# A change to a kernel

A Trainium2 kernel in Tile for eight cores. Each change is traced through the code before it is run; then its result is given, and at the end why.

## The inputs

From the reference program:

~~~python
kernel_name = 'mk_xattn_ffn_d1_seqx_r2_02179f'
~~~

The reference program's inputs, by name, type and shape, before any split over the cores:

~~~text
x: bfloat16 [32, 512, 512]
ctx_1024: bfloat16 [32, 512, 512]
L0_xattn_Wq: bfloat16 [512, 512]
L0_xattn_bq: bfloat16 [512]
L0_xattn_Wk: bfloat16 [512, 512]
L0_xattn_bk: bfloat16 [512]
L0_xattn_Wv: bfloat16 [512, 512]
L0_xattn_bv: bfloat16 [512]
L0_ffn_W: bfloat16 [512, 512]
L0_ffn_b: bfloat16 [512]
L0_ffn_lora_down: bfloat16 [4, 100]
L0_ffn_lora_up: bfloat16 [50, 4]
L0_ffn_down_aux: bfloat16 [100, 512]
L0_ffn_up_aux: bfloat16 [512, 50]
~~~

## The kernel

This version passes the check below.

~~~python
from concourse import mybir
from concourse.bass import MemoryType
from concourse.libnrt import PhysicalAddress, logical_to_physical_core_id
from concourse.masks import make_identity
from concourse.replica_groups import get_dma_mask_from_physical
P = 128
D = 512
T = 4
R = 8
C = D // R
NB = 4
EPS = 1e-5
BF = mybir.dt.bfloat16
F32 = mybir.dt.float32
ALU = mybir.AluOpType
ACTF = mybir.ActivationFunctionType
AX = mybir.AxisListType.X
GROUP = [list(range(8))]
def input_shard_spec():
    every = ("core_a", "core_b", "hbm")
    return {
        "x": (every, None, None),
        "ctx_1024": (every, None, None),
        "L0_xattn_Wk": (None, every),
        "L0_ffn_W": (every, None),
        "L0_ffn_up_aux": (every, None),
    }
def kernel(tc, ins, outs):
    nc = tc.nc
    x, ctx = ins["x"], ins["ctx_1024"]
    V, S, PE, G = nc.vector, nc.scalar, nc.tensor, nc.gpsimd
    outv = outs[0].rearrange("(r b) (t p) d -> b t p r d", b=NB, p=P)
    def tiled(ap):
        return ap.rearrange("(t p) d -> p t d", p=P)
    with (
        tc.sbuf_pool(name="const", bufs=1) as cst,
        tc.tile_pool(name="dr", bufs=1, space=MemoryType.DRAM) as dr,
        tc.sbuf_pool(name="work", bufs=2) as wk,
        tc.sbuf_pool(name="small", bufs=8) as sm,
        tc.psum_pool(name="mm", bufs=6) as pmm,
        tc.psum_pool(name="tp", bufs=2) as ptp,
    ):
        recv_d = dr.tile([2, 7, P, T * D], BF, name="recv_d")
        recv = cst.tile([P, 7, 2, T * D], BF, name="recv")
        xs = [cst.tile([P, T, D], BF, name=f"x{b}") for b in range(NB)]
        xb = [cst.tile([P, T, D], BF, name=f"xb{b}") for b in range(NB)]
        cs = [wk.tile([P, T, D], BF, name="cs") for b in range(NB)]
        wq = cst.tile([P, T, D], BF, name="wq")
        wks = cst.tile([P, T, C], BF, name="wks")
        wvT = cst.tile([P, T, D], BF, name="wvT")
        wvn = cst.tile([P, T, D], BF, name="wvn")
        m_sb = cst.tile([P, T, D], BF, name="m_sb")
        wfs = cst.tile([C, D], BF, name="wfs")
        wcs = cst.tile([C, D], BF, name="wcs")
        m_own = cst.tile([P, T * C + 2], BF, name="m_own")
        m_all = cst.tile([P, R, T * C + 2], BF, name="m_all")
        wf_own = cst.tile([P, T * C], BF, name="wf_own")
        wf_all = cst.tile([P, R, T * C], BF, name="wf_all")
        ident = cst.tile([P, P], BF, name="ident")
        bv_bc = cst.tile([P, D], BF, name="bv_bc")
        b_bc = cst.tile([P, D], BF, name="b_bc")
        bq_c = cst.tile([P, T], BF, name="bq_c")
        c_col = cst.tile([P, T], F32, name="c_col")
        ldT = cst.tile([100, 4], BF, name="ldT")
        lup = cst.tile([50, 4], BF, name="lup")
        dax = cst.tile([100, D], BF, name="dax")
        uas = cst.tile([C, 50], BF, name="uas")
        uasT = cst.tile([50, C], BF, name="uasT")
        t1 = cst.tile([4, D], BF, name="t1")
        wsum = cst.tile([C, 1], F32, name="wsum")
        t1sum = cst.tile([4, 1], F32, name="t1sum")
        t2 = cst.tile([4, C], BF, name="t2")
        eps_c = cst.tile([P, 1], F32, name="eps_c")
        cold = cst.tile([P, D], BF, name="cold")
        junk = cst.tile([P, D], BF, name="junk")
        S.preload_act_table_set("natural_log_exp_and_others")
        V.memset(cold[:], 0.0)
        with nc.allow_non_contiguous_dma(reason="small"):
            nc.sync.dma_start(cs[0][:], tiled(ctx[0]))
            nc.sync.dma_start(wvn[:], tiled(ins["L0_xattn_Wv"]))
            nc.sync.dma_start(wks[:], tiled(ins["L0_xattn_Wk"]))
            nc.sync.dma_start(wq[:], tiled(ins["L0_xattn_Wq"]))
            nc.sync.dma_start(bq_c[:], ins["L0_xattn_bq"].rearrange("(t p) -> p t", p=P))
            nc.sync.dma_start(xs[0][:], tiled(x[0]))
            nc.sync.dma_start(ldT[:], ins["L0_ffn_lora_down"].rearrange("r d -> d r"))
        nc.sync.dma_start(lup[:], ins["L0_ffn_lora_up"][:])
        nc.sync.dma_start(uas[:], ins["L0_ffn_up_aux"][:])
        nc.sync.dma_start(dax[:], ins["L0_ffn_down_aux"][:])
        nc.sync.dma_start(wfs[:], ins["L0_ffn_W"][:])
        nc.sync.dma_start(bv_bc[:], ins["L0_xattn_bv"][:].partition_broadcast(P))
        nc.sync.dma_start(b_bc[:], ins["L0_ffn_b"][:].partition_broadcast(P))
        nc.sync.dma_start(cs[1][:], tiled(ctx[1]))
        nc.sync.dma_start(xs[1][:], tiled(x[1]))
        for b in range(2, NB):
            nc.sync.dma_start(cs[b][:], tiled(ctx[b]))
            nc.sync.dma_start(xs[b][:], tiled(x[b]))
        V.memset(eps_c[:], EPS)
        make_identity(nc, ident[:])
        def land(b, s):
            return recv_d[b, s] if b < 2 else recv[:, s, b - 2, :]
        def prep_m():
            ps = pmm.tile([P, D], F32, name="mm")
            for dt in range(T):
                for e in range(T):
                    PE.matmul(ps[:, dt * C:(dt + 1) * C], wq[:, e, dt * P:(dt + 1) * P], wks[:, e, :], start=e == 0, stop=e == T - 1)
            S.copy(m_own[:, 0:T * C], ps[:, 0:T * C])
            pc = pmm.tile([P, D], F32, name="mm")
            for h in range(2):
                for e in range(T):
                    PE.matmul(pc[h * C:(h + 1) * C, 0:1], wks[:, e, :], bq_c[:, e:e + 1], start=e == 0, stop=e == T - 1)
            hi = m_own[:, T * C:T * C + 1]
            V.tensor_copy(hi, pc[:, 0:1])
            V.tensor_sub(m_own[:, T * C + 1:], pc[:, 0:1], hi)
        def warm(n):
            ps = pmm.tile([P, D], F32, name="mm")
            for _ in range(n):
                PE.matmul(ps[:], cold[:, 0:P], cold[:], start=True, stop=True)
        def f_center_in():
            S.activation(junk[0:C, :], wfs[:], ACTF.Copy, accum_out=wsum[:])
        def f_t1_pe():
            tp = ptp.tile([P, 2, T, P], BF, name="tp")
            PE.transpose(tp[0:50, 0, 0, 0:C], uas[:], ident[0:C, 0:C])
            ps = pmm.tile([P, D], F32, name="mm")
            PE.matmul(ps[0:4, :], ldT[:], dax[:], start=True, stop=True)
            return tp, ps
        def f_t1_act(tp, ps):
            S.copy(uasT[:], tp[0:50, 0, 0, 0:C])
            S.activation(t1[:], ps[0:4, :], ACTF.Copy, accum_out=t1sum[:])
        def f_t2():
            ps = pmm.tile([P, D], F32, name="mm")
            PE.matmul(ps[0:4, 0:C], lup[:], uasT[:], start=True, stop=True)
            S.copy(t2[:], ps[0:4, 0:C])
        def f_t1c():
            V.tensor_scalar(t1sum[:], t1sum[:], 1.0 / D, None, ALU.mult)
            V.tensor_scalar(t1[:], t1[:], t1sum[:], None, ALU.subtract)
            V.tensor_scalar(wsum[:], wsum[:], -1.0 / D, None, ALU.mult)
        def f_w():
            ps = pmm.tile([P, D], F32, name="mm")
            PE.matmul(ps[0:C, :], t2[:], t1[:], start=True, stop=True)
            V.scalar_tensor_tensor(wcs[:], ps[0:C, :], wsum[:], wfs[:], ALU.add, ALU.add)
        def f_wt():
            tp = ptp.tile([P, 2, T, P], BF, name="tp")
            for k in range(T):
                PE.transpose(tp[:, 0, k, 0:C], wcs[:, k * P:(k + 1) * P], ident[0:C, 0:C])
            S.copy(wf_own[:].rearrange("p (k c) -> p k c", k=T), tp[:, 0, :, 0:C])
        def gather(every, own):
            with tc.collective(replica_groups=GROUP, shared_outs=[every[:]], sems=1) as cc:
                cc.remote_dma_broadcast_einops(every[:], own[:], remote_sem=cc.sems[0], repeat="R p f -> S p R f")
                cc.wait_inc(cc.sems[0], 16, acquire=[every[:]])
        def unpack_m():
            for h in range(2):
                half = slice(h * C, (h + 1) * C)
                G.tensor_add(c_col[half, :], m_all[half, h::2, T * C], m_all[half, h::2, T * C + 1])
            for e in range(T):
                G.tensor_copy(
                    m_sb[:, e, :].rearrange("p (k r c) -> p k r c", k=T, r=2),
                    m_all[:, 2 * e:2 * e + 2, 0:T * C].rearrange("p r (k c) -> p k r c", k=T),
                )
        def add_bv(b):
            for t in range(T):
                G.tensor_add(xb[b][:, t, :], xs[b][:, t, :], bv_bc[:])
        def transpose_pair(dst, src, t0, eng, wide=False):
            if wide:
                tp = pmm.tile([P, D], F32, name="mm")[:].bitcast(BF).rearrange("p (j k n) -> p j k n", j=2, k=T)
            else:
                tp = ptp.tile([P, 2, T, P], BF, name="tp")[:]
            for j in range(2):
                for k in range(T):
                    PE.transpose(tp[:, j, k, :], src[:, t0 + j, k * P:(k + 1) * P], ident[:])
            o = dst[:, :, t0 * P:(t0 + 2) * P].rearrange("p k (j n) -> p j k n", j=2)
            if eng is V:
                V.tensor_copy(o, tp)
            else:
                S.copy(o, tp)
        def transpose_tile(dst, src, t):
            tp = ptp.tile([P, T, P], BF, name="tp")
            for k in range(T):
                PE.transpose(tp[:, k, :], src[:, t, k * P:(k + 1) * P], ident[:])
            S.copy(dst[:, :, t * P:(t + 1) * P], tp[:])
        def u_stat(b, t):
            if t == 0:
                st_b[b]["mv"] = sm.tile([P, T, 2], F32, name="mva")
            st = sm.tile([P, 6], F32, name="sta")
            V.bn_stats(st[:], xs[b][:, t, :])
            V.bn_aggr(st_b[b]["mv"][:, t, :], st[:])
        def u_stat_act_sum(b, t):
            mv = st_b[b]["mv"]
            S.activation(junk[:], xs[b][:, t, :], ACTF.Copy, accum_out=mv[:, t, 0:1])
        def u_stat_mean(b, t):
            mv = st_b[b]["mv"]
            nmean = st_b[b]["nm1"] = sm.tile([P, 1], F32, name="nm1", bufs=1)
            V.tensor_scalar(mv[:, t, 0:1], mv[:, t, 0:1], 1.0 / D, None, ALU.mult)
            V.tensor_scalar(nmean[:], mv[:, t, 0:1], -1.0, None, ALU.mult)
        def u_stat_act_sq(b, t):
            mv = st_b[b]["mv"]
            S.activation(junk[:], xs[b][:, t, :], ACTF.Square, bias=st_b[b]["nm1"][:], accum_out=mv[:, t, 1:2])
        def u_rstd(b, t0=0, t1=T, summed=False):
            if t0 == 0:
                st_b[b]["rstd"] = sm.tile([P, T], F32, name="rstda")
            rstd, var = st_b[b]["rstd"], st_b[b]["mv"][:, :, 1]
            if summed:
                S.activation(rstd[:, t0:t1 - 1], var[:, t0:t1 - 1], ACTF.Ln, bias=eps_c[:])
                S.activation(rstd[:, t1 - 1:t1], var[:, t1 - 1:t1], ACTF.Ln, bias=eps_c[:], scale=1.0 / D)
            else:
                S.activation(rstd[:, t0:t1], var[:, t0:t1], ACTF.Ln, bias=eps_c[:])
            S.activation(rstd[:, t0:t1], rstd[:, t0:t1], ACTF.Exp, scale=-0.5)
        def u_xn(b, t):
            if t == 0:
                st_b[b]["xn"] = wk.tile([P, T, D], BF, name="xn", bufs=1)
            d = st_b[b]
            V.tensor_scalar(d["xn"][:, t, :], xs[b][:, t, :], d["mv"][:, t, 0:1], d["rstd"][:, t:t + 1], ALU.subtract, ALU.mult)
        st_b = [dict() for _ in range(NB)]
        def u_ln(b):
            for t in range(T if b > 1 else 0):
                u_stat(b, t)
            u_rstd(b)
            for t in range(T):
                u_xn(b, t)
        def u_ct(b, t0, eng=None):
            if t0 == 0:
                st_b[b]["cT"] = wk.tile([P, T, D], BF, name="cT")
            transpose_pair(st_b[b]["cT"], cs[b], t0, eng or (S if t0 else V))
        def u_xt(b, t0, eng=None):
            if t0 == 0:
                st_b[b]["xT"] = wk.tile([P, T, D], BF, name="xT")
            transpose_pair(st_b[b]["xT"], st_b[b]["xn"], t0, eng or (S if t0 else V))
        def u_v(b, t):
            if t == 0:
                st_b[b]["v"] = wk.tile([P, T, D], BF, name="v", bufs=3)
            ps = mm4(st_b[b]["cT"], t, wvT)
            S.copy(st_b[b]["v"][:, t, :], ps[:])
        def u_q(b, e):
            if e == 0:
                st_b[b]["qT"] = wk.tile([P, T, D], BF, name="qT")
            ps = pmm.tile([P, D], F32, name="mm")
            for k in range(T):
                PE.matmul(ps[:], m_sb[:, e, k * P:(k + 1) * P], st_b[b]["xT"][:, k, :], start=k == 0, stop=k == T - 1)
            V.tensor_scalar(st_b[b]["qT"][:, e, :], ps[:], c_col[:, e:e + 1], None, ALU.add)
        def mm4(lhs, t, rhs):
            ps = pmm.tile([P, D], F32, name="mm")
            for k in range(T):
                PE.matmul(ps[:], lhs[:, k, t * P:(t + 1) * P], rhs[:, k, :], start=k == 0, stop=k == T - 1)
            return ps
        def u_s(b, t):
            d = st_b[b]
            if t == 0:
                for n in ("p", "pT", "x1", "x1T"):
                    d[n] = wk.tile([P, T, D], BF, name=n)
            ps = mm4(d["qT"], t, d["cT"])
            nm = sm.tile([P, 1], F32, name="nm")
            V.reduce_max(nm[:], ps[:], AX, negate=True)
            rs = sm.tile([P, 1], F32, name="rs")
            ri = d["ri", t] = sm.tile([P, 1], F32, name="ri")
            S.activation(d["p"][:, t, :], ps[:], ACTF.Exp, bias=nm[:], accum_out=rs[:])
            V.reciprocal(ri[:], rs[:])
        def u_pt(b, t):
            transpose_tile(st_b[b]["pT"], st_b[b]["p"], t)
        def u_av(b, t):
            d = st_b[b]
            ps = mm4(d["pT"], t, d["v"])
            x1 = d["x1"]
            sx = sm.tile([P, 1], F32, name="sx")
            V.scalar_tensor_tensor(x1[:, t, :], ps[:], d["ri", t][:], xb[b][:, t, :], ALU.mult, ALU.add, accum_out=sx[:])
            nmean = sm.tile([P, 1], F32, name="nmean")
            V.tensor_scalar(nmean[:], sx[:], -1.0 / D, None, ALU.mult)
            ss = sm.tile([P, 1], F32, name="ss")
            d["nmean", t], d["ss", t] = nmean, ss
        def u_x1t(b, t):
            d = st_b[b]
            transpose_tile(d["x1T"], d["x1"], t)
            ss = d["ss", t]
            S.activation(junk[:], d["x1"][:, t, :], ACTF.Square, bias=d["nmean", t][:], accum_out=ss[:])
            r2 = d["r2", t] = sm.tile([P, 1], F32, name="r2")
            S.activation(r2[:], ss[:], ACTF.Ln, bias=eps_c[:], scale=1.0 / D)
            S.activation(r2[:], r2[:], ACTF.Exp, scale=-0.5)
            x1b = d["x1b", t] = wk.tile([P, D], BF, name="x1b")
            V.tensor_add(x1b[:], d["x1"][:, t, :], b_bc[:])
        def u_ffn_last(b, t):
            d = st_b[b]
            for h in range(2):
                cols = slice(h * D // 2, (h + 1) * D // 2)
                ps = pmm.tile([P, D], F32, name="mm")
                for k in range(T):
                    PE.matmul(
                        ps[:, cols], d["x1T"][:, k, t * P:(t + 1) * P],
                        wf_all[:, h * R // 2:(h + 1) * R // 2, k * C:(k + 1) * C], start=k == 0, stop=k == T - 1,
                    )
                V.scalar_tensor_tensor(xb[b][:, t, cols], ps[:, cols], d["r2", t][:], d["x1b", t][:, cols], ALU.mult, ALU.add)
        def u_ffn(b, t):
            d = st_b[b]
            if b * T + t == NB * T - 1:
                return u_ffn_last(b, t)
            ps = pmm.tile([P, D], F32, name="mm")
            for k in range(T):
                PE.matmul(ps[:], d["x1T"][:, k, t * P:(t + 1) * P], wf_all[:, :, k * C:(k + 1) * C], start=k == 0, stop=k == T - 1)
            V.scalar_tensor_tensor(xb[b][:, t, :], ps[:], d["r2", t][:], d["x1b", t][:], ALU.mult, ALU.add)
        def go(f, j):
            if 0 <= j < NB * T:
                f(j // T, j % T)
        def slot(i, fill_a, fill_b):
            go(u_av, i)
            go(u_pt, i + 1)
            for f in fill_a:
                f()
            go(u_ffn, i - 1)
            go(u_s, i + 2)
            go(u_x1t, i)
            for f in fill_b:
                f()
        def front(b):
            if b >= NB:
                return [([], [])] * T
            return [
                ([lambda: u_ln(b), lambda: u_ct(b, 0)], [lambda: u_ct(b, 2), lambda: u_v(b, 0)]),
                ([lambda: u_v(b, 1), lambda: u_xt(b, 0)], [lambda: u_v(b, 2), lambda: u_xt(b, 2)]),
                ([lambda: u_v(b, 3), lambda: u_q(b, 0)], [lambda: u_q(b, 1)]),
                ([lambda: u_q(b, 2)], [lambda: u_q(b, 3)]),
            ]
        with tc.manual_schedule(engines={mybir.EngineType.PE, mybir.EngineType.DVE, mybir.EngineType.Activation, mybir.EngineType.Pool}):
            warm(7)
            u_ct(0, 0)
            u_ct(0, 2, V)
            transpose_pair(wvT, wvn, 0, V, True)
            transpose_pair(wvT, wvn, 2, V, True)
            warm(3)
            prep_m()
            gather(m_all, m_own)
            u_v(0, 0)
            u_stat(0, 0)
            u_stat_act_sum(0, 3)
            u_stat(0, 1)
            u_v(0, 1)
            tp_ps = f_t1_pe()
            u_stat_mean(0, 3)
            u_rstd(0, 0, 2)
            u_stat(0, 2)
            u_stat_act_sq(0, 3)
            u_xn(0, 0)
            u_xn(0, 1)
            u_rstd(0, 2, 4, True)
            f_t1_act(*tp_ps)
            u_xn(0, 2)
            u_xn(0, 3)
            u_v(0, 2)
            u_v(0, 3)
            u_xt(0, 0)
            f_t2()
            u_xt(0, 2, V)
            f_center_in()
            unpack_m()
            f_t1c()
            add_bv(0)
            for t in range(T):
                u_q(0, t)
                if t == 0:
                    f_w()
                if t == 1:
                    f_wt()
                    gather(wf_all, wf_own)
                u_stat(1, t)
            for b in range(1, NB):
                add_bv(b)
        fr = front(1)
        u_s(0, 0)
        for f in fr[0][0]:
            f()
        u_s(0, 1)
        for f in fr[0][1]:
            f()
        u_pt(0, 0)
        for f in fr[1][0] + fr[1][1]:
            f()
        for b in range(NB):
            nf = front(b + 2)
            for t in range(T):
                slot(b * T + t, *(fr[t + 2] if t < 2 else nf[t - 2]))
            fr = nf
        slot(NB * T, [], [])
        pieces = [(b, t, 0, D) for b in range(NB - 1) for t in range(T)]
        pieces += [(NB - 1, t, h, h + D // 2) for t in range(T) for h in (0, D // 2)]
        with tc.collective(replica_groups=GROUP, shared_outs=[recv[:], recv_d[:]], sems=len(pieces)) as cc:
            for arm in tc.SwitchCoreId([mybir.EngineType.Pool, mybir.EngineType.SP], n=128):
                lg = arm.logical
                r = lg % 8
                root = logical_to_physical_core_id(lg - r, arm.node_id_4)
                if r:
                    dst = PhysicalAddress.from_phys(root, node_id=arm.node_id_4)
                    mask = get_dma_mask_from_physical(int(arm) % 128, root)
                    mask = sum(1 << i for i in [i for i in range(16) if mask >> i & 1][:8])
                    for i, (b, t, lo, hi) in enumerate(pieces):
                        cc.remote_dma(
                            land(b, r - 1)[:, t * D + lo:t * D + hi], xb[b][:, t, lo:hi],
                            remote_sem=cc.sems[i], pid=dst.pnc, routing_id=dst.rid, dma_engine_mask=mask,
                        )
                else:
                    cc.wait_entry_barrier(synchronizes=[recv[:], recv_d[:]])
                    for i, (b, t, lo, hi) in enumerate(pieces):
                        nc.sync.dma_start(outv[b, t, :, 0, lo:hi], xb[b][:, t, lo:hi])
                        cols = slice(t * D + lo, t * D + hi)
                        got = recv_d[b][:, :, cols] if b < 2 else recv[:, :, b - 2, cols]
                        cc.wait_inc(cc.sems[i], 7 * 8, acquire=[got])
                        src = got.rearrange("s p d -> p s d") if b < 2 else got
                        nc.sync.dma_start(outv[b, t, :, 1:8, lo:hi], src)
~~~

## The check

Each version is built for the chip and then run in the instruction-level simulator with its race detector on. The run must end, and the outputs must be finite and agree with the reference within bounds. A version can fail by a data race, a semaphore race, a deadlock, NaN or inf, wrong values, a read of memory that it has not written, or a refusal by the build. The simulator fills memory that was never written with NaN and refuses most reads of bytes that still belong to an earlier tile. Tile gives a tile its slot at its first write; tiles of one tag take their slots in the order in which the code first writes them, while other ready work may be reordered; a deadlock over slots is found when the kernel is built.

## Change 1, to the kernel above

~~~diff
--- before.py
+++ after.py
@@ -78,10 +78,10 @@
         with nc.allow_non_contiguous_dma(reason="small"):
             nc.sync.dma_start(cs[0][:], tiled(ctx[0]))
             nc.sync.dma_start(wvn[:], tiled(ins["L0_xattn_Wv"]))
+            nc.sync.dma_start(xs[0][:], tiled(x[0]))
             nc.sync.dma_start(wks[:], tiled(ins["L0_xattn_Wk"]))
             nc.sync.dma_start(wq[:], tiled(ins["L0_xattn_Wq"]))
             nc.sync.dma_start(bq_c[:], ins["L0_xattn_bq"].rearrange("(t p) -> p t", p=P))
-            nc.sync.dma_start(xs[0][:], tiled(x[0]))
             nc.sync.dma_start(ldT[:], ins["L0_ffn_lora_down"].rearrange("r d -> d r"))
         nc.sync.dma_start(lup[:], ins["L0_ffn_lora_up"][:])
         nc.sync.dma_start(uas[:], ins["L0_ffn_up_aux"][:])
@@ -89,8 +89,6 @@
         nc.sync.dma_start(wfs[:], ins["L0_ffn_W"][:])
         nc.sync.dma_start(bv_bc[:], ins["L0_xattn_bv"][:].partition_broadcast(P))
         nc.sync.dma_start(b_bc[:], ins["L0_ffn_b"][:].partition_broadcast(P))
-        nc.sync.dma_start(cs[1][:], tiled(ctx[1]))
-        nc.sync.dma_start(xs[1][:], tiled(x[1]))
         for b in range(2, NB):
             nc.sync.dma_start(cs[b][:], tiled(ctx[b]))
             nc.sync.dma_start(xs[b][:], tiled(x[b]))
@@ -150,9 +148,9 @@
         def unpack_m():
             for h in range(2):
                 half = slice(h * C, (h + 1) * C)
-                G.tensor_add(c_col[half, :], m_all[half, h::2, T * C], m_all[half, h::2, T * C + 1])
+                V.tensor_add(c_col[half, :], m_all[half, h::2, T * C], m_all[half, h::2, T * C + 1])
             for e in range(T):
-                G.tensor_copy(
+                V.tensor_copy(
                     m_sb[:, e, :].rearrange("p (k r c) -> p k r c", k=T, r=2),
                     m_all[:, 2 * e:2 * e + 2, 0:T * C].rearrange("p r (k c) -> p k r c", k=T),
                 )
@@ -319,33 +317,35 @@
         with tc.manual_schedule(engines={mybir.EngineType.PE, mybir.EngineType.DVE, mybir.EngineType.Activation, mybir.EngineType.Pool}):
             warm(7)
             u_ct(0, 0)
-            u_ct(0, 2, V)
+            u_ct(0, 2)
             transpose_pair(wvT, wvn, 0, V, True)
             transpose_pair(wvT, wvn, 2, V, True)
             warm(3)
-            prep_m()
-            gather(m_all, m_own)
             u_v(0, 0)
             u_stat(0, 0)
             u_stat_act_sum(0, 3)
             u_stat(0, 1)
             u_v(0, 1)
-            tp_ps = f_t1_pe()
             u_stat_mean(0, 3)
             u_rstd(0, 0, 2)
             u_stat(0, 2)
             u_stat_act_sq(0, 3)
+            prep_m()
+            gather(m_all, m_own)
+            nc.scalar.dma_start(cs[1][:], tiled(ctx[1]))
             u_xn(0, 0)
             u_xn(0, 1)
             u_rstd(0, 2, 4, True)
-            f_t1_act(*tp_ps)
+            nc.scalar.dma_start(xs[1][:], tiled(x[1]))
+            u_v(0, 2)
             u_xn(0, 2)
             u_xn(0, 3)
-            u_v(0, 2)
+            u_xt(0, 0, V)
             u_v(0, 3)
-            u_xt(0, 0)
+            tp_ps = f_t1_pe()
+            u_xt(0, 2, V)
+            f_t1_act(*tp_ps)
             f_t2()
-            u_xt(0, 2, V)
             f_center_in()
             unpack_m()
             f_t1c()
@@ -376,8 +376,9 @@
                 slot(b * T + t, *(fr[t + 2] if t < 2 else nf[t - 2]))
             fr = nf
         slot(NB * T, [], [])
-        pieces = [(b, t, 0, D) for b in range(NB - 1) for t in range(T)]
-        pieces += [(NB - 1, t, h, h + D // 2) for t in range(T) for h in (0, D // 2)]
+        pieces = [(b, t, 2, 0, D) for b in range(NB - 1) for t in (0, 2)]
+        pieces[-1:] = [(NB - 2, t, 1, 0, D) for t in (2, 3)]
+        pieces += [(NB - 1, t, 1, h, h + D // 2) for t in range(T) for h in (0, D // 2)]
         with tc.collective(replica_groups=GROUP, shared_outs=[recv[:], recv_d[:]], sems=len(pieces)) as cc:
             for arm in tc.SwitchCoreId([mybir.EngineType.Pool, mybir.EngineType.SP], n=128):
                 lg = arm.logical
@@ -387,17 +388,20 @@
                     dst = PhysicalAddress.from_phys(root, node_id=arm.node_id_4)
                     mask = get_dma_mask_from_physical(int(arm) % 128, root)
                     mask = sum(1 << i for i in [i for i in range(16) if mask >> i & 1][:8])
-                    for i, (b, t, lo, hi) in enumerate(pieces):
+                    for i, (b, t, n, lo, hi) in enumerate(pieces):
                         cc.remote_dma(
-                            land(b, r - 1)[:, t * D + lo:t * D + hi], xb[b][:, t, lo:hi],
+                            land(b, r - 1)[:, t * D + lo:(t + n - 1) * D + hi], xb[b][:, t:t + n, lo:hi].rearrange("p t d -> p (t d)") if n > 1 else xb[b][:, t, lo:hi],
                             remote_sem=cc.sems[i], pid=dst.pnc, routing_id=dst.rid, dma_engine_mask=mask,
                         )
                 else:
                     cc.wait_entry_barrier(synchronizes=[recv[:], recv_d[:]])
-                    for i, (b, t, lo, hi) in enumerate(pieces):
-                        nc.sync.dma_start(outv[b, t, :, 0, lo:hi], xb[b][:, t, lo:hi])
-                        cols = slice(t * D + lo, t * D + hi)
+                    for i, (b, t, n, lo, hi) in enumerate(pieces):
+                        for j in range(t, t + n):
+                            nc.sync.dma_start(outv[b, j, :, 0, lo:hi], xb[b][:, j, lo:hi])
+                        cols = slice(t * D + lo, (t + n - 1) * D + hi)
                         got = recv_d[b][:, :, cols] if b < 2 else recv[:, :, b - 2, cols]
                         cc.wait_inc(cc.sems[i], 7 * 8, acquire=[got])
-                        src = got.rearrange("s p d -> p s d") if b < 2 else got
-                        nc.sync.dma_start(outv[b, t, :, 1:8, lo:hi], src)
+                        for j in range(n):
+                            part = got[:, :, j * D:j * D + hi - lo]
+                            src = part.rearrange("s p d -> p s d") if b < 2 else part
+                            nc.sync.dma_start(outv[b, t + j, :, 1:8, lo:hi], src)
~~~

### Trace

1. The diff, hunk by hunk.
   - Load hunk 1: the `xs[0]` load moves ahead of `wks`, `wq` and `bq_c` on the sync queue.
   - Load hunk 2: the sync loads of `cs[1]` and `xs[1]` are removed from before the loop `for b in range(2, NB)`. Tag `cs` in pool `wk` is touched.
   - `unpack_m`: five ops move from `G` to `V`. They read `m_all` and write `c_col` and `m_sb`.
   - Schedule block: `u_ct(0, 2)` evacuates on `S`; `prep_m` and the gather come after the first `v` and statistics work; `f_t1_pe`, `f_t1_act` and `u_xt` are reordered. Tags `mm` and `tp` are touched.
   - The same block issues `cs[1]` and `xs[1]` from `nc.scalar`.
   - Output hunk: `pieces` gains a tile count `n`; the remote DMAs, semaphores and output stores follow it.

2. Load order. `xs[0]` is a `const` tile with its own name, so moving its load changes no slot sharing. Its readers are `u_stat(0, t)`, `u_stat_act_sum(0, 3)`, `u_xn(0, t)` and `add_bv(0)`, all later in the code. Nothing here is left unwritten.

3. `unpack_m` on VectorE. The add for `h=1` reads two slices of `m_all` at partitions 64..127 and writes `c_col[64:128, :]`. Both SBUF inputs start in the same quadrant, so the two-input hazard in the Trainium skill's VectorE page does not arise. Shapes: `h::2` over R=8 gives 4 columns, and `c_col` has T=4. The copies go from [P, 2, 4, 64], rearranged to [P, 4, 2, 64], into a matching view of `m_sb`. All operands are in SBUF, and the bytes of `m_all` come from the gather, which precedes it with `acquire=[every[:]]`. Legal.

4. PSUM tags in the reordered block. After `u_xt(0, 0, V)` takes one `tp` slot, `f_t1_pe` takes the other. Then `u_xt(0, 2, V)` needs a third tile, which waits for the VectorE copy of `u_xt(0, 0)`. Does that copy depend on anything later on PE? It needs only its own transposes and the earlier `u_xn` work, so it closes. `f_wt` later takes the slot that `f_t1_act` frees through `S.copy(uasT...)`, issued well before. For `mm`, each tile from `u_v`, `prep_m` and `f_t1_pe` has its evacuation issued before six further tiles are taken. No cycle from PSUM slots shows.

5. `u_ct(0, 2)` without an engine: `eng or (S if t0 else V)` gives `S` for `t0=2`. `S.copy` reads PSUM and writes `cT` in SBUF, which is legal for ScalarE.

6. Output pieces. The first list is (b, 0, 2) and (b, 2, 2) for b=0..2, six entries. `pieces[-1:]` replaces (2, 2, 2) with (2, 2, 1) and (2, 3, 1), giving seven. Eight halves for b=3 bring it to 15, and `sems=len(pieces)` is 15.
   - First piece: destination columns 0 to (0+2-1)·512+512 = 1024; source `xb[0][:, 0:2, :]` flattened to 1024. They match.
   - Middle piece (2, 2, 1, 0, 512): columns 1024..1536, source 512. They match.
   - Last piece (3, 3, 1, 256, 512): columns 1792..2048, source 256. They match.

7. Receiving side. Each piece has one remote DMA per sender, so the count `7 * 8` per semaphore with eight engines in `mask` still fits. `part` takes columns `j * D` to `j * D + hi - lo`: 0..512 and 512..1024 for n=2, 0..256 for a half. For b<2 `got` is [7, P, cols] and is rearranged to [P, 7, cols]; for b≥2 it is already [P, 7, cols]. All 16 row tiles are stored. This hunk closes.

8. The moved `cs[1]` load. The tiles are `cs = [wk.tile([P, T, D], BF, name="cs") for b in range(NB)]` and `wk` has `bufs=2`, so four tiles share two slots. The slot is given at first write, in code order of the writes. Before the change that order is cs[0], cs[1], cs[2], cs[3]; cs[2] reuses cs[0]'s slot once the `u_ct(0, ·)` transposes finish.

9. After the change the writes stand in this order: `cs[0]` in the first DMA block; then the loop `for b in range(2, NB)` writes `cs[2]` and `cs[3]`; then `nc.scalar.dma_start(cs[1][:], tiled(ctx[1]))` inside the schedule block. Slots by hand:
   - cs[0] takes slot 0.
   - cs[2] takes slot 1.
   - cs[3] waits for a release. cs[0] is last read by `u_ct(0, 2)`, so slot 0 comes free and cs[3] takes it.
   - cs[1] needs cs[2] or cs[3] released.

10. Can cs[2] be released before cs[1] is written? Its only readers are the transposes of `u_ct(2, 0)` and `u_ct(2, 2)`, reached through `front(2)`, first inside `slot(2, ...)`. They write a `tp` tile. `u_ct(1, 0)` and `u_ct(1, 2)` come earlier through `fr[0]` and also write `tp` tiles, reading `cs[1]`. Tiles of one tag are first written in code order, so batch 2's `tp` tiles cannot precede batch 1's. Reordering outside `manual_schedule` therefore gives no escape. cs[3] is read later still, by `u_ct(3, ·)`.

11. A second chain confirms it. The cs[1] DMA is issued from Activation inside `manual_schedule`, which names that engine. The ScalarE work written after it, such as `u_rstd(0, 2, 4, True)` and the `u_v(0, 2)` copy, stands behind it in that order. Batch 0's later work cannot finish, so the schedule cannot reach `u_ct(2, ·)` by that route either.

12. Could cs[1] take its slot before cs[2]? The tag's first writes follow code order, and the loop over 2 and 3 is printed first. That does not hold. `xs[1]` has no such trouble: it is a `const` tile of its own name.

13. Weighing. Steps 2 to 7 close. Steps 8 to 12 give a cycle on every schedule: cs[1]'s write waits for the release of cs[2] or cs[3], those wait for batch 2 or 3 transposes, and those wait for batch 1 transposes, which read cs[1]. Such a slot deadlock is found when the kernel is built, before any value is computed. The forecast is a deadlock over tag `cs`.

Verdict before the run: it deadlocks (chance of passing: 3 in 100).

### Result

The version deadlocked.

~~~text
concourse.bass_interp.DeadlockException: Deadlock detected!
Tile cs_122 (needed by I-297, InstDMACopy from kernel.py::335) is waiting for a slot of tag 'cs' (without tag= or offset=, a tile's tag is its name) of pool 'work' (bufs=2); all of that tag's slots are held by cs_123, cs_124.
If the tiles on a line above must be live at the same time, raise bufs= for their tag or give some of them another tag.
Core 0, ins I-301, InstActivation from kernel.py::200 deadlocked waiting for instruction I-297, InstDMACopy from kernel.py::335 to start in instruction I-301
Core 0, ins I-302, InstActivation from kernel.py::201 deadlocked waiting for instruction I-301, InstActivation from kernel.py::200 to start in instruction I-302
Core 0, ins I-303, InstActivation from kernel.py::204 deadlocked waiting for instruction I-302, InstActivation from kernel.py::201 to complete in instruction I-303
Core 0, ins I-303, InstActivation from kernel.py::204 deadlocked waiting for instruction I-301, InstActivation from kernel.py::200 to complete in instruction I-303
Core 0, ins I-304, InstDMACopy from kernel.py::339 deadlocked waiting for instruction I-303, InstActivation from kernel.py::204 to start in instruction I-304
Core 0, ins I-310, InstTensorCopy from kernel.py::229 deadlocked waiting for instruction I-304, InstDMACopy from kernel.py::339 to start in instruction I-310
Core 0, ins I-311, InstTensorScalarPtr from kernel.py::209 deadlocked waiting for instruction I-303, InstActivation from kernel.py::204 to complete in instruction I-311
Core 0, ins I-311, InstTensorScalarPtr from kernel.py::209 deadlocked waiting for instruction I-301, InstActivation from kernel.py::200 to complete in instruction I-311
Core 0, ins I-312, InstTensorScalarPtr from kernel.py::209 deadlocked waiting for instruction I-302, InstActivation from kernel.py::201 to complete in instruction I-312
Core 0, ins I-312, InstTensorScalarPtr from kernel.py::209 deadlocked waiting fo
~~~

## Trying a fix

Steps 9 and 10 found it: `cs_122`, needed by I-297, is `cs[1]`, loaded at line 335; `cs_123` and `cs_124`, `cs[2]` and `cs[3]`, hold both slots. The first writes can return to index order. Moving the later two loads keeps the deferred `nc.scalar` load; a third slot costs 4 KiB.

~~~diff
--- before.py
+++ after.py
@@ -91,5 +91,4 @@
         nc.sync.dma_start(b_bc[:], ins["L0_ffn_b"][:].partition_broadcast(P))
         for b in range(2, NB):
-            nc.sync.dma_start(cs[b][:], tiled(ctx[b]))
             nc.sync.dma_start(xs[b][:], tiled(x[b]))
         V.memset(eps_c[:], EPS)
@@ -361,4 +360,6 @@
             for b in range(1, NB):
                 add_bv(b)
+        for b in range(2, NB):
+            nc.sync.dma_start(cs[b][:], tiled(ctx[b]))
         fr = front(1)
         u_s(0, 0)
~~~

The first writes become `cs[0]`, `cs[1]`, `cs[2]`, `cs[3]`. `cs[1]` finds the second slot free; `cs[2]` waits only for batch 0's transposes and `cs[3]` for batch 1's, all before their own readers. No space or count changes, and `xs[2]` and `xs[3]` stay in place for `add_bv`. The remaining risk is a fault in the reordered block or the merged output pieces that the deadlock hid; both counts and shapes close by hand. Chance of passing: 88 in 100.

The patched version passed the check.

The run confirms that the four first writes in index order close the cycle, and the check finds no second fault behind it; the patched version was not run on a chip. The patch cures the fault for the check. It keeps the whole change and gives up only the early place of the `cs[2]` and `cs[3]` loads. They could also stand directly after the `nc.scalar` load of `cs[1]`, which no try ran.

## Why change 1 failed

The deciding rule is Tile's slot rule, stated with the check: a tile gets its slot at its first write, and tiles of one tag are first written in code order. With `bufs=2` the third and fourth `cs` tiles, counted by first write, must each find an earlier one whose last reader can run. Before the change, the sync loads of `cs[1]` and `xs[1]` stood ahead of `for b in range(2, NB)`, and the first of them kept the first writes in index order. After it `cs[1]` comes fourth, and the readers of `cs[2]` and `cs[3]`, which hold the slots, come after its own.

On a chip. The build stops while the instructions are being ordered, so no program exists and nothing reaches a chip.

The trace in hindsight. Steps 8 to 10 decided it. The waits that step 11 names on Activation show in the message as well. Its "The ScalarE work written after it, such as `u_rstd(0, 2, 4, True)`" holds.

Step 7's "the count `7 * 8` per semaphore with eight engines in `mask` still fits" rests on how a remote DMA counts, which the printed lines only suggest. The failing build tests nothing of it, but the patched version keeps those lines and passed. The same pass settles the doubts over `unpack_m` on VectorE and over the `tp` and `mm` order.

Two details are wrong, and the verdict rests on neither. Step 1's "five ops move from `G` to `V`" is a miscount: the loops issue two adds and four copies, six instructions. Step 2's list of the readers of `xs[0]` leaves out `u_stat_act_sq(0, 3)`, which is also later in the code.

To carry over. When the first write of one of several tiles sharing a tag, such as a load, is moved, list the first writes of all of that tag's tiles in code order against `bufs`, and check that each slot's release does not depend on a tile still waiting.
